# A change to a kernel

A Trainium2 kernel in raw Bass. Each change is traced through the code before it is run; then its result is given, and at the end why.

## The inputs

From the reference program:

~~~python
kernel_name = 'mk_conv_attn_hybrid_d2_conv_nchw128_r2_8d187c'
~~~

The reference program's inputs, by name, type and shape:

~~~text
x: float32 [4, 64, 32, 32]
L0_conv_gamma: float32 [64]
L0_conv_beta: float32 [64]
L0_conv_W_in: float32 [256, 64]
L0_conv_conv_w: float32 [128, 1, 4]
L0_conv_conv_b: float32 [128]
L0_conv_W_x: float32 [36, 128]
L0_conv_W_dt: float32 [128, 4]
L0_conv_b_dt: float32 [128]
L0_conv_A_log: float32 [128, 16]
L0_conv_D_skip: float32 [128]
L0_conv_W_out: float32 [64, 128]
L0_conv_W_p: float32 [64, 64]
L0_conv_b_p: float32 [64]
L0_conv_s1: float32 [1]
L0_conv_s2: float32 [1]
L1_attn_Wq: float32 [64, 64]
L1_attn_Wk: float32 [64, 64]
L1_attn_Wv: float32 [64, 64]
L1_ffn_ffn_w1: float32 [33, 19, 64, 256]
L1_ffn_ffn_b1: float32 [33, 19, 256]
L1_ffn_ffn_w2: float32 [33, 19, 256, 64]
L1_ffn_ffn_b2: float32 [33, 19, 64]
L1_ffn_wq: float32 [33, 19, 64, 64]
L1_ffn_wk: float32 [33, 19, 64, 64]
L1_ffn_wv: float32 [33, 19, 64, 64]
L1_ffn_wo: float32 [33, 19, 64, 64]
L1_ffn_attn_mask: bool [33, 19]
L1_ffn_ffn_mask: bool [33, 19]
~~~

## The kernel

This version passes the check below. Parts that the changes do not touch are left out, as marked.

~~~python
import concourse.bass as bass
from concourse import mybir
from contextlib import ExitStack
FP32 = mybir.dt.float32
BF16 = mybir.dt.bfloat16
I32 = mybir.dt.int32
U32 = mybir.dt.uint32
U8 = mybir.dt.uint8
ALU = mybir.AluOpType
ACT = mybir.ActivationFunctionType
AX = mybir.AxisListType
B, C, L = 4, 64, 1024
DI, NS, DR = 128, 16, 4
NSEQ = 2 * B
NSTEP, NOPS, HID = 33, 19, 256
XW = L + 4
HALF = 512
T2C = 2 * L
VW = 66
EPS = 1e-5
SCALE = float(C) ** -0.5
IDN, PAIR, CEN, MEAN, CAUS, SELV, IOTA, PERM = 0, 128, 256, 384, 512, 640, 672, 744
# ... lines 23 to 38 left out
        def sem(name):
            return ctx.enter_context(nc.semaphore(tag + name))
# ... lines 41 to 58 left out
        for sem, count in counts:
            eng.sem_inc(sem, count)
    def prime_pe(self, pe):
        for sem, count in ((self.q_full, 4), (self.k_full, 4), (self.v_full, 4), (self.s_full, 2 * self.GRP),
                           (self.turned, 4 * self.GRP), (self.o_full, self.GRP)):
            pe.sem_inc(sem, count)
    def prime_act(self, act):
        for sem, count in ((self.q_out, 4), (self.v_act, 2), (self.p_done, 2 * self.GRP), (self.pts_act, 2 * self.GRP), (self.rb_out, self.GRP)):
            act.sem_inc(sem, count)
    def prime_dve(self, dve):
        for sem, count in ((self.k_out, 4), (self.v_dve, 2), (self.nm_done, 2 * self.GRP), (self.pts_dve, 2 * self.GRP),
                           (self.rc_done, self.GRP), (self.o_out, self.GRP)):
# ... lines 71 to 154 left out
    def pe_turn(self, pe, k, g, r):
        nc = self.nc
        pe.wait_ge(self.p_done, 2 * (self.GRP * k + g) + r + 1)
        if g == 0 and r == 0 and not self.causal:
            pe.wait_ge(self.q_out, 4 * k + 4)
            pe.wait_ge(self.k_out, 4 * k + 4)
        for h, (a, m) in enumerate(self.halves(g)):
            if r == 0 and not (self.small(g) and self.small(g - 1)):
                atleast(pe, self.pts_act, self.evacs_done(k, g))
            if r == 0 and self.small(g - 1):
                atleast(pe, self.pts_dve, self.evacs_done(k, g))
            if r == 1 and self.small(g):
                atleast(pe, self.pts_act, self.evacs_done(k, g))
            if r == 1 and not self.small(g):
                pe.wait_ge(self.pts_dve, self.evacs_done(k, g) + len(self.halves(g)))
            o = self.turn_start(g, r)
            for j in range(a, a + m, 128):
                last = nc.tensor.transpose(self.pt[:, o + j:o + j + 128], self.p[g % 2][r][:, j:j + 128],
                                           self.w["cst"][:, IDN:IDN + 128])
            last.then_inc(self.turned, 1)
    def pe_values(self, pe, k, g, early=None):
        nc, p, bank = self.nc, g // 8, (self.ob, self.rb)[g % 2]
# ... lines 177 to 271 left out
        bank = (self.ob, self.rb)[g % 2]
# ... lines 273 to 298 left out
def build_all(nc, w, inp, scr, out):
    ctx = ExitStack()
    with ctx:
        def sb(name, shape, dt=FP32):
# ... lines 303 to 305 left out
        def sem(name):
            return ctx.enter_context(nc.semaphore(name))
        POOLED = (1, 4, 6, 8, 10, 12, 14)
        NP = len(POOLED)
        NHH, NHC, NCC, NDA, NDB, LAG = 4, 3, 4, 3, 2, 3
        LAST, UNITS, SKIP_AT, AHEAD = NSEQ - 1, NS * NSEQ, 8, 1
        u2_all = sb("u2_all", [DI, 2 * L])
        u2 = [u2_all[:, i * L:(i + 1) * L] for i in range(2)]
# ... lines 314 to 318 left out
        dtu = [dtu_all[:, i * L:(i + 1) * L] for i in range(2)]
        yg = [sb(f"yg_{i}", [DI, L]) for i in range(2)]
        bc3 = [sb(f"bc3_{i}", [128, L], BF16) for i in range(2)]
        bcf = sb("bcf", [32, L])
        da = [sb(f"da_{i}", [DI, L]) for i in range(NDA)]
        hh_all = sb("hh_all", [DI, NHH * L])
        hh = [hh_all[:, i * L:(i + 1) * L] for i in range(NHH)]
        hc = [sb(f"hc_{i}", [DI, L]) for i in range(NHC)]
        cc = [sb(f"cc_{i}", [DI, L]) for i in range(NCC)]
        bb = [sb(f"bb_{i}", [DI, L]) for i in range(2 if NP else 0)]
        dbu = [sb(f"dbu_{i}", [DI, L]) for i in range(NDB if NP else 0)]
        ex, rl = sb("ex", [DI, L]), sb("rl", [DI, L])
        pb = [ps(f"pb_{i}", [DI, L]) for i in range(2)]
        px = [ps(f"px_{h}", [128, HALF]) for h in range(2)]
        py = ps("py", [DI, L])
# ... lines 334 to 336 left out
        px_full = [sem(f"px_full{h}") for h in range(2)]
        px_free = [sem(f"px_free{h}") for h in range(2)]
        u_done, hi_done, mid_done, lo_done, bcf_done = (
            sem("u_done"), sem("hi_done"), sem("mid_done"), sem("lo_done"), sem("bcf_done"))
        g_done, d_read, e_done, one_done, lost_done, ln_done, dt_done, dtu_done = (
            sem("g_done"), sem("d_read"), sem("e_done"), sem("one_done"), sem("lost_done"),
            sem("ln_done"), sem("dt_done"), sem("dtu_done"))
        scr_in = sem("scr_in")
        c_in = [sem(f"c_in{i}") for i in range(NCC)]
        bb_in = [sem(f"bb_in{i}") for i in range(2)]
        ident, xs = w["cst"][:, IDN:IDN + 128], w["xs"]
        def half(h):
            return slice(h * HALF, (h + 1) * HALF)
# ... lines 350 to 359 left out
        X, GATE, BC, BHI, BMID, DT, ADD = range(1, 8)
        def full(s, piece):
            if s == 0:
                return {X: 1, DT: 2, ADD: 3}[piece]
# ... lines 364 to 374 stand in the diff
            return full(2 * b + 3, ADD) + 1 if b < B - 1 else full_gate(LAST) + 1
        def freed(s):
            return 1 + 2 * (s - 1) + outs_before(s - 1) if s else 0
        def freed_out(b):
            return freed(2 * b + 3) + 2 if b < B - 1 else freed(NSEQ)
        cst = w["cst"]
        nat = gate[1][:, :].rearrange("p (s c) -> p s c", c=128)
        NCA, NCB, NBC, NO, NP_, NQ, NK, NV = range(8)
        nat2 = da[1][:, 0:512].rearrange("p (s c) -> p s c", c=128)
        win, win_gates = yg[0][:, 0:2 * C].rearrange("p (j c) -> p j c", j=2), yg[0][:, C:3 * C]
        nat_x, nat_dt, conv_w, a_log = da[1][0:DR, 512:640], yg[0][:, 256:260], yg[0][:, 260:264], yg[0][:, 264:280]
        vecs, svec = yg[0][0:6, 384:512], yg[0][0:2, 512:640]
        wdtT = yg[0][0:DR, 640:768]
        wpg, wpT = yg[0][:, 768:896], yg[0][:, 896:1024]
        sval = sb("sval", [2, 1])
        mixed_done, wp_out = sem("mixed_done"), sem("wp_out")
# ... lines 391 to 402 stand in the diff
        x_in = [sem(f"x_in{p}") for p in range(2)]
        scaled, turned, turn_out, s_spread, vec_used = sem("scaled"), sem("turned"), sem("turn_out"), sem("s_spread"), sem("vec_used")
        a_exp, stats_done, aggr_done, pair_done, gn_chain = (
            sem("a_exp"), sem("stats_done"), sem("aggr_done"), sem("pair_done"), sem("gn_chain"))
        gsd_done, grs_done, z0_done, dev_done, sq_done, var_done = (
            sem("gsd_done"), sem("grs_done"), sem("z0_done"), sem("dev_done"), sem("sq_done"), sem("var_done"))
# ... lines 409 to 415 stand in the diff
        xst, vv_at = w["xst"], (B + 2) * XW
        small = gate[0]
        bufs = {"qt": u2_all, "kt": dt_all, "vv": xs[:, vv_at:vv_at + T2C].rearrange("p (g r c) -> p g r c", g=T2C // 128, r=2),
                "p": [[bb[0], bb[1]], [dbu[0], dbu[1]]], "pts": [[da[0], da[1]], [cc[0], cc[1]]],
# ... lines 420 to 436 left out
        def bank(t, h):
            return t[:, h * HALF:(h + 1) * HALF]
# ... lines 439 to 486 left out
        def run(eng, state, attend, feed, select=None):
# ... lines 488 to 521 left out
                    step()
# ... lines 523 to 528 stand in the diff
            if s == 0:
                pe.wait_ge(lo_set, h + 1)
                pe.wait_ge(hi_set, h + 1)
# ... lines 532 to 537 stand in the diff
        def pe_bc(pe, s, h):
            pe.wait_ge(u_done, 2 * s + h + 1)
# ... lines 540 to 552 stand in the diff
        def pe_bc_less_mid(pe, s, h):
            pe.wait_ge(mid_done, 2 * s + h + 1)
            nc.tensor.matmul(bc_at(s, h), w["less"][:, 1, :], bc3[s % 2][:, half(h)], start=False, stop=True,
                             skip_group_check=True).then_inc(px_full[h] if s else bc0_full[h], 1)
        def pe_dt(pe, s, h):
# ... lines 558 to 563 stand in the diff
            pe.wait_ge(ln_done, 2 * s + h + 1)
# ... lines 565 to 571 stand in the diff
                pe.wait_ge(px_free[h], freed(NSEQ))
# ... lines 573 to 575 left out
                last = nc.tensor.matmul(px[h][part(t), :], w["wg"][rows, q % 2, rows], xs[rows, at:at + HALF], start=True, stop=True)
# ... lines 577 to 587 left out
        def pe_sum(pe, u):
            if u < 0:
                return
            q, n = divmod(u, NS)
            pe.wait_ge(hc_done, u + 1)
# ... lines 593 to 603 stand in the diff
                                     start=False, stop=False, skip_group_check=True)
        def pe_out_early(pe, b):
            for h in range(2):
                pe.wait_ge(px_free[h], freed_out(b))
# ... lines 608 to 614 left out
        def pe_out_late(pe, b):
            to = part(b % 2)
            for r in range(2):
                pe.wait_ge(y_free, 2 * (2 * b + 1) + r + 1)
                for s in range(2):
                    for t in range(2):
                        last = nc.tensor.matmul(px[t][to, :], w["wo"][part(t), part(r)], yg[s][part(t), half(r)],
                                                start=False, stop=(r == 1 and s == 1), skip_group_check=True)
                        if r == 1 and s == 1:
# ... lines 624 to 640 stand in the diff
            if n == 2:
                pe.wait_ge(vec_in, 16 * 6)
            if n == 3:
                pe.wait_ge(act_w_in, 16 * 8)
            if n == WDT + 1:
                pe.wait_ge(mixed_done, 7)
            atleast(pe, turn_out, n - 1)
            if n == WDT:
                pe.wait_ge(turn_out, 4)
                nc.tensor.matmul(turn_at(n), nat_x, wdtT, start=True, stop=True).then_inc(turned, 1)
                return
            src, rows, to, _ = turns[n]
            if n == len(turns) - 1:
                pe.wait_ge(s_spread, 2)
# ... lines 655 to 680 stand in the diff
                if c < 2:
                    pe.wait_ge(g_done, 2 * LAST + c + 1)
# ... lines 683 to 693 left out
            nc.tensor.matmul(mid[c], w["wp"][:, :], w["xm2"][:, col(c)], start=True, stop=True).then_inc(map_full, 1)
# ... lines 695 to 701 left out
            nc.tensor.matmul(qk[c][0], w["wq1"][:, :], zq[:, col(c)], start=True, stop=True).then_inc(at.q_full, 1)
            nc.tensor.matmul(qk[c][1], w["wk1"][:, :], zq[:, col(c)], start=True, stop=True).then_inc(at.k_full, 1)
# ... lines 704 to 707 left out
                last = nc.tensor.matmul(v_at[m][:, j * 128:(j + 1) * 128], zq[:, g * 128:(g + 1) * 128], w["wv1"][:, :],
                                        start=True, stop=True)
# ... lines 710 to 809 left out
        def _(pe):
# ... lines 811 to 813 left out
            pe_pair(pe, 0)
            for h in range(2):
# ... lines 816 to 849 stand in the diff
                pe_b(pe, u + 1)
                pe_sum(pe, u - LAG)
                for h in range(2):
                    if q < LAST:
# ... lines 854 to 867 left out
                    if q % 2 == 0 and q > 0:
                        if n == 13 and h == 0:
                            pe_out_early(pe, q // 2 - 1)
                        if n == 14 and h == 0:
# ... lines 872 to 877 stand in the diff
            pe_first_pair(pe, NS)
# ... lines 879 to 949 left out
        def act_x(act, s, h):
            act.wait_ge(px_full[h], full(s, X))
            if s >= 2:
                act.wait_ge(hc_used, 2 * (NS * (s - 2) + SKIP_AT) + 2)
# ... lines 954 to 965 stand in the diff
        def act_lo(act, s, h):
            act.wait_ge(px_full[h], full(s, BMID))
            nc.scalar.activation(bc3[s % 2][96:128, half(h)], px[h][96:128, :], ACT.Copy).then_inc(lo_done, 1)
            act.wait_ge(lo_done, 2 * s + h + 1)
            act.sem_inc(px_free[h], 1)
        def act_dt(act, s, h):
            act.wait_ge(px_full[h], full(s, DT))
            nc.scalar.activation(ex[:, half(h)], px[h][:, :], ACT.Abs, bias=w["bdt"][:, :])
            nc.scalar.activation(rl[:, half(h)], px[h][:, :], ACT.Relu, bias=w["bdt"][:, :]).then_inc(d_read, 1)
        def act_one(act, s, h):
            act.wait_ge(d_read, 2 * s + h + 1)
            nc.scalar.activation(ex[:, half(h)], ex[:, half(h)], ACT.Exp, scale=-1.0).then_inc(e_done, 1)
            act.wait_ge(e_done, 2 * s + h + 1)
            nc.scalar.activation(px[h][:, :], ex[:, half(h)], ACT.Identity, bias=w["mone"][:, :], scale=-1.0).then_inc(one_done, 1)
# ... lines 980 to 991 stand in the diff
            atleast(act, y_free, 2 * (q - 2) + h + 1)
            nc.scalar.activation(gate[q % 2][:, half(h)], px[h][:, :], ACT.Silu).then_inc(g_done, 1)
        def act_exp(act, u):
# ... lines 995 to 1009 left out
                to = da[k % NDA]
# ... lines 1011 to 1016 stand in the diff
            act.sem_inc(px_free[h], 1)
# ... lines 1018 to 1078 left out
        def act_feed(act, k, ka, e, n, b):
            for c in range(NCH):
                for r in range(2):
                    act.wait_ge(z1_full, 4 * (NCH * k + c) + r + 1)
                    if r == 0:
                        act.wait_ge(z2_full, NCH * k + c - 1)
# ... lines 1085 to 1090 stand in the diff
            act.dma_start(nat_x, inp["W_x"][0:DR, :]).then_inc(act_w_in, 16)
            act.dma_start(nat_dt, inp["W_dt"]).then_inc(act_w_in, 16)
            act.preload_act_table_set("natural_log_exp_and_others")
# ... lines 1094 to 1099 left out
            def square(p, h):
                act.wait_ge(dev_done, 2 * p + h + 1)
# ... lines 1102 to 1108 stand in the diff
            def group(p):
                act.wait_ge(gn_chain, 3 * p + 3)
                nc.scalar.activation(gdev[:, p:p + 1], gdev[:, p:p + 1], ACT.Ln, bias=w["eps"][:, :]).then_inc(gsd_done, 1)
                act.wait_ge(gsd_done, p + 1)
                nc.scalar.activation(grs[:, p:p + 1], gdev[:, p:p + 1], ACT.Exp, scale=-0.5).then_inc(grs_done, 1)
            def raised(h):
                act.wait_ge(zn_done, h + 1)
                if h == 0:
                    act.wait_ge(turn_out, 3)
                    act.wait_ge(pad_set, 1)
                nc.scalar.activation(xs[C:128, 4 + h * HALF:4 + (h + 1) * HALF], zn[0][0:C, half(h)], ACT.Identity,
                                     bias=w["bet"][0:C, :], scale=w["gam"][0:C, :]).then_inc(hi_set, 1)
# ... lines 1121 to 1149 stand in the diff
                q, n = divmod(u, NS)
                if u == 0 or n != AHEAD + 1:
# ... lines 1152 to 1154 left out
                for h in range(2):
                    if q < LAST:
# ... lines 1157 to 1169 left out
                        if n == 11 + h:
                            act_dt_out(act, q + 1, h)
                    if n == 2:
# ... lines 1173 to 1178 stand in the diff
                act_q(act, c)
            for r in range(2):
# ... lines 1181 to 1237 left out
        def dve_lost(dve, s, h):
            dve.wait_ge(one_done, 2 * s + h + 1)
            nc.vector.scalar_tensor_tensor(ex[:, half(h)], px[h][:, :], 1.0, ex[:, half(h)],
                                           ALU.add, ALU.add).then_inc(lost_done, 1)
        def dve_dtu(dve, s, h):
# ... lines 1243 to 1258 stand in the diff
            else:
                k = own_count(u)
# ... lines 1261 to 1263 left out
                decay, drive = da[k % NDA], pb[u % 2]
            dve.wait_ge(da_done, u + 1)
            atleast(dve, hc_done, u - NHH + 1)
# ... lines 1267 to 1272 stand in the diff
                    for t in range(2):
                        dve.wait_ge(px_full[t], full_out(q // 2 - 1))
                nc.vector.tensor_tensor(yg[q % 2][:, half(h)], py[:, half(h)], gate[q % 2][:, half(h)], ALU.mult).then_inc(y_free, 1)
        def dve_turned(dve, n):
# ... lines 1277 to 1286 stand in the diff
            here = slice(p, p + 1)
            dve.wait_ge(pair_done, p + 1)
            nc.vector.tensor_tensor(gdev[:, here], mv[:, p, 0:1], pg[p][:, 0:1], ALU.subtract).then_inc(gn_chain, 1)
            nc.vector.tensor_copy(gm[:, here], pg[p][:, 0:1]).then_inc(gn_chain, 1)
            dve.wait_ge(gn_chain, 3 * p + 1)
            nc.vector.scalar_tensor_tensor(gdev[:, here], gdev[:, here], gdev[:, here], pg[p][:, 1:2], ALU.mult, ALU.add).then_inc(gn_chain, 1)
        def dve_normed(dve, p, h):
            dve.wait_ge(grs_done, p + 1)
            dve.wait_ge(gn_chain, 3 * p + 3)
            at = p * L + h * HALF
            nc.vector.tensor_scalar(z0[p][:, half(h)], w["xst"][:, at:at + HALF], gm[:, p:p + 1], grs[:, p:p + 1],
# ... lines 1298 to 1303 stand in the diff
            if h == 0:
                dve.wait_ge(turn_out, 3)
                dve.wait_ge(pad_set, 1)
            nc.vector.tensor_scalar(xs[0:C, 3 + h * HALF:3 + (h + 1) * HALF], zn[0][0:C, half(h)], w["gam"][0:C, :], w["bet"][0:C, :],
                                    ALU.mult, ALU.add).then_inc(lo_set, 1)
# ... lines 1309 to 1320 stand in the diff
            nc.vector.tensor_tensor(mid[c], mid[c], sd_at(c), ALU.mult).then_inc(za_done, 1)
            dve.wait_ge(za_done, c + 1)
            nc.vector.scalar_tensor_tensor(t1[:, col(c)], mid[c], w["bp"][:, :], xst[:, col(c)], ALU.add, ALU.add).then_inc(t1_done, 1)
# ... lines 1324 to 1420 left out
        @block.vector
# ... lines 1422 to 1428 stand in the diff
            dve.wait_ge(win_in, 16 * 3)
            for slot, lo, hi in ((NCA, 3, 2), (NCB, 1, 0)):
# ... lines 1431 to 1469 stand in the diff
                    dve_y(dve, q - 1)
# ... lines 1471 to 1480 stand in the diff
                dve_k(dve, c)
# ... lines 1482 to 1578 left out
        def _(pool):
# ... lines 1580 to 1605 left out
            nc.gpsimd.tensor_scalar(svec, svec, sval[:, :], None, ALU.mult).then_inc(s_spread, 1)
            pool.wait_ge(cst_in, 16)
            nc.gpsimd.tensor_scalar(w["less"][:, 0, :], cst[:, IDN:IDN + 128], -1.0, None, ALU.mult).then_inc(sel_done, 1)
# ... lines 1609 to 1622 stand in the diff
                for i, at in ((0, IDN + C * k), (1, PERM)):
                    for r in range(2):
                        nc.gpsimd.tensor_scalar(w["skip"][rows, i, C * r:C * r + C], cst[rows, at:at + C],
# ... lines 1626 to 1633 stand in the diff
                pool_drive(pool, u + 2)
# ... lines 1635 to 1686 left out
        def sp_b(sp, u):
# ... lines 1688 to 1690 left out
            if n < 3:
                sp.wait_ge(scr_in, 16 * (q + 1))
            atleast(sp, pooled_done, k - 1)
# ... lines 1694 to 1702 stand in the diff
            for i, name in ((0, "conv_b"), (1, "b_dt"), (2, "D_skip")):
                sp.dma_start(vecs[i:i + 1, :], inp[name].rearrange("(a d) -> a d", a=1)).then_inc(vec_in, 16)
            for i, name in ((3, "gamma"), (4, "beta"), (5, "b_p")):
# ... lines 1706 to 1728 stand in the diff
                    sp_scratch(sp, q + 1)
            sp.wait_ge(y_free, 2 * LAST)
# ... lines 1731 to 1760 left out
        for name, shape in scan_only.items():
# ... lines 1762 to 1789 left out
    arrays, inp = {}, {}
# ... lines 1791 to 1802 left out
~~~

## The check

Each version is built for the chip and then run in the instruction-level simulator with its race detector on. The run must end, and the outputs must be finite and agree with the reference within bounds. A version can fail by a data race, a semaphore race, a deadlock, NaN or inf, wrong values, a read of memory that it has not written, or a refusal by the build. The simulator fills memory that was never written with NaN and refuses most reads of bytes that still belong to an earlier tile. The race detector takes semaphore waits and drains, with what follows from them, as order. Queue order serves between TensorE's matmuls and transposes, except in the row-tile case below; on another engine it does not order a compute instruction's write after an earlier compute instruction's read, whatever the distance. It also counts as data races, when nothing orders them, two engines on one PSUM bank and 32-partition quadrant, reads included; two matmuls from different row tiles of one tiling mode into one bank and quadrant; and two Pool instructions in which different Q7 cores both read or both write the same 16 partitions, the cores being counted from each operand's start partition. A wait on an engine's compute instruction covers its earlier compute instructions. Most reads of SBUF or PSUM bytes last written under another tensor's name are refused, padding included.

## Change 1, to the kernel above

~~~diff
--- before.py
+++ after.py
@@ -364,11 +364,6 @@
             return 3 + 7 * (s - 1) + outs_before(s - 1) + piece
         def bc_at(s, h):
             return px[h][:, :] if s else pb[1][:, h * HALF:(h + 1) * HALF]
-        def wait_bc(eng, s, h, piece):
-            if s:
-                eng.wait_ge(px_full[h], full(s, piece))
-            else:
-                eng.wait_ge(bc0_full[h], piece - GATE)
         def full_gate(q):
             return full(q + 1, GATE if q < LAST else X)
         def full_out(b):
@@ -391,12 +386,12 @@
         a_in, bc0_full = sem("a_in"), [sem(f"bc0_full{h}") for h in range(2)]
         stats, mv = sb("stats", [128, 2, 2, 6]), sb("mv", [128, 2, 2])
         gm, gdev, grs = sb("gm", [128, 2]), sb("gdev", [128, 2]), sb("grs", [128, 2])
-        z0, zn = [dbu[p] for p in range(2)], [hh[p] for p in range(2)]
-        sq, sd = [dt[1], u2[1]], [dtu[1], yg[1]]
-        aff = [[hc[0], hc[1]], [dt[1], dtu[1]]]
-        dev_at = [[t[:, h * HALF:(h + 1) * HALF] for h in range(2)] for t in (pb[0], py)]
-        var_at = [[px[h][:, :] for h in range(2)], [pb[0][:, h * HALF:(h + 1) * HALF] for h in range(2)]]
-        pg = [dev_at[p][0][:, 0:2] for p in range(2)]
+        z0, zn = [dbu[0], yg[1]], [hh[0], yg[1]]
+        sq, sd = [dt[1], yg[0]], [dtu[1], yg[0]]
+        aff = [[hc[0], hc[1]], [w["xm2"][:, 0:L], w["xm2"][:, L:T2C]]]
+        var_at = [px[h][:, :] for h in range(2)]
+        dev_at = [[pb[0][:, h * HALF:(h + 1) * HALF] for h in range(2)], var_at]
+        pg = [dev_at[0][p][:, 0:2] for p in range(2)]
         ones_set, pad_set, nat_set = sem("ones_set"), sem("pad_set"), sem("nat_set")
         cst_in, win_in, vec_in, act_w_in, late_in, s_in = (
             sem("cst_in"), sem("win_in"), sem("vec_in"), sem("act_w_in"), sem("late_in"), sem("s_in"))
@@ -409,7 +404,7 @@
         sd_done, rs_done, zn_done, lo_set, hi_set, aff_done = (
             sem("sd_done"), sem("rs_done"), sem("zn_done"), sem("lo_set"), sem("hi_set"), sem("aff_done"))
         xs_in = [sem(f"xs_in{s}") for s in range(NSEQ)]
-        late_turned, late_out, wpg_done, wp_full = sem("late_turned"), sem("late_out"), sem("wpg_done"), sem("wp_full")
+        late_turned, late_out, wp_full = sem("late_turned"), sem("late_out"), sem("wp_full")
         sel_done, small_done, skip_set = sem("sel_done"), sem("small_done"), sem("skip_set")
         def xs_at(s):
             return ((s % 2) * B + s // 2) * XW
@@ -523,6 +518,7 @@
             with eng.If(eng.snap(word_regs[0]) < NSTEP):
                 more()
             return n_steps
+        xd = inp["x"].rearrange("(p r) c h w -> p (r c) (h w)", r=2)
         block = ctx.enter_context(nc.Block())
         def pe_x(pe, s, h):
             atleast(pe, px_free[h], freed(s))
@@ -532,6 +528,10 @@
                 pe.wait_ge(rs_done, h + 1)
             elif h == 0:
                 pe.wait_ge(xs_in[s], 32)
+                if s == 1:
+                    pe.wait_ge(turn_out, WDT + 5)
+            if s == 2:
+                pe.wait_ge(zn_done, 2 + h + 1)
             at = xs_at(s) + h * HALF
             nc.tensor.matmul(px[h][:, :], w["wca"][:, s % 2, :], xs[:, at + 3:at + 3 + HALF], start=True, stop=False)
             nc.tensor.matmul(px[h][:, :], w["wcb"][:, s % 2, :], xs[:, at + 1:at + 1 + HALF], start=False, stop=True).then_inc(px_full[h], 1)
@@ -540,13 +540,13 @@
             if s:
                 pe.wait_ge(g_done, 2 * (s - 1) + h + 1)
             else:
-                pe.wait_ge(turn_out, len(turns))
+                pe.wait_ge(turn_out, WDT)
             nc.tensor.matmul(bc_at(s, h), w["wbc"][:, :], u2[s % 2][:, half(h)], start=True, stop=False,
                              skip_group_check=True).then_inc(px_full[h] if s else bc0_full[h], 1)
         def pe_bc_less_hi(pe, s, h):
             pe.wait_ge(hi_done, 2 * s + h + 1)
             if s == 0:
-                pe.wait_ge(sel_done, 4)
+                pe.wait_ge(sel_done, 3)
             pe.wait_ge(bcf_done, 2 * s + h + 1)
             nc.tensor.matmul(bc_at(s, h), w["less"][:, 0, :], bc3[s % 2][:, half(h)], start=False, stop=False,
                              skip_group_check=True).then_inc(px_full[h] if s else bc0_full[h], 1)
@@ -558,6 +558,8 @@
             pe.wait_ge(u_done, 2 * s + h + 1)
             if s:
                 pe.wait_ge(px_free[h], freed(s) + 1)
+            else:
+                pe.wait_ge(turn_out, WDT + 1)
             nc.tensor.matmul(px[h][:, :], w["wdt"][:, :], u2[s % 2][:, half(h)], start=True, stop=False,
                              skip_group_check=True).then_inc(px_full[h], 1)
         def pe_dt_add(pe, s, h):
@@ -565,7 +567,17 @@
             nc.tensor.matmul(px[h][:, :], ident, ex[:, half(h)], start=False, stop=False, skip_group_check=True)
             nc.tensor.matmul(px[h][:, :], ident, rl[:, half(h)], start=False, stop=True,
                              skip_group_check=True).then_inc(px_full[h], 1)
+        def pe_sum0(pe, h):
+            if h == 0:
+                pe.wait_ge(turn_out, len(turns))
+            pe.wait_ge(d_read, h + 1)
+            nc.tensor.matmul(bank(py, h), ident, rl[:, half(h)], start=True, stop=False, skip_group_check=True)
+        def pe_sum0_lost(pe, h):
+            pe.wait_ge(lost_done, h + 1)
+            nc.tensor.matmul(bank(py, h), ident, ex[:, half(h)], start=False, stop=True, skip_group_check=True).then_inc(px_full[h], 1)
         def pe_gate(pe, q, h):
+            if q == 0:
+                pe.wait_ge(late_out, 1)
             if q < LAST:
                 pe.wait_ge(u_done, 2 * (q + 1) + h + 1)
             else:
@@ -593,11 +605,15 @@
             for r in range(2):
                 if n == 0:
                     atleast(pe, y_free, 2 * (q - 1) + r + 1)
+                if u == 0:
+                    pe.wait_ge(wp_out, 3)
                 for t in range(2):
                     last = nc.tensor.matmul(py[part(t), half(r)], ident[part(r), part(r)], hc[u % NHC][part(r), half(t)],
                                             start=(n == 0), stop=(n == NS - 1), skip_group_check=True)
                 last.then_inc(hc_used, 1)
         def pe_skip(pe, q):
+            if q == 0:
+                pe.wait_ge(sel_done, 5)
             for r in range(2):
                 for t in range(2):
                     nc.tensor.matmul(py[part(t), half(r)], w["dskd"][part(r), part(r)], u2[q % 2][part(r), half(t)],
@@ -624,17 +640,17 @@
                             last.then_inc(px_full[t], 1)
         early = [(nat[:, NCA, :], 128, w["wca"][:, 0, :], 1.0), (nat[:, NCB, :], 128, w["wcb"][:, 0, :], 1.0),
                  (vecs[:, :], 6, w["vcol"][:, 0, :], 1.0), (nat_dt, 128, wdtT, 1.0), (nat[:, NBC, :], 128, w["wbc"][:, :], 1.0)]
-        later = [(win_gates, 128, w["wg"][:, 0, :], 1.0), (nat[:, NO, :], 128, w["wo"][:, :], 1.0),
-                 (svec, 2, w["scol"][:, :], 1.0)]
-        mixed = [(nat2[:, 0, :], 128, w["wca"][:, 1, :], 1.0), (nat2[:, 1, :], 128, w["wcb"][:, 1, :], 1.0),
-                 (nat2[:, 2, :], 128, w["wg"][:, 1, :], 1.0), (nat2[0:6, 3, :], 6, w["vcol"][:, 1, :], 1.0)]
-        late = [(nat[:, NP_, :], wpT), (nat[:, NQ, :], w["wq1"][:, :]), (nat[:, NK, :], w["wk1"][:, :]), (nat[:, NV, :], w["wv1"][:, :])]
+        mixed = [(nat2[0:6, 3, :], 6, w["vcol"][:, 1, :], 1.0),
+                 (nat2[:, 0, :], 128, w["wca"][:, 1, :], 1.0), (nat2[:, 1, :], 128, w["wcb"][:, 1, :], 1.0),
+                 (nat2[:, 2, :], 128, w["wg"][:, 1, :], 1.0)]
+        later = [(svec, 2, w["scol"][:, :], 1.0)]
+        late = [(win_gates, w["wg"][:, 0, :]), (nat[:, NO, :], w["wo"][:, :]), (nat[:, NP_, :], wpT), (nat[:, NQ, :], w["wq1"][:, :]), (nat[:, NK, :], w["wk1"][:, :]), (nat[:, NV, :], w["wv1"][:, :])]
         WDT = len(early)
         turns = early + [None] + mixed + later
         def turn_at(n, shape=(128, 128)):
-            return pb[1][0:shape[0], (n % 2) * HALF:(n % 2) * HALF + shape[1]]
+            return py[0:shape[0], (n % 2) * HALF:(n % 2) * HALF + shape[1]]
         def late_at(n):
-            return pb[0][:, (n % 2) * HALF:(n % 2) * HALF + 128]
+            return py[:, (n % 2) * HALF:(n % 2) * HALF + 128]
         def pe_turn(pe, n):
             if n == 0:
                 pe.wait_ge(scaled, 4)
@@ -655,26 +671,31 @@
             nc.tensor.transpose(turn_at(n, to.shape), src, cst[0:rows, IDN:IDN + rows]).then_inc(turned, 1)
         def pe_pair(pe, p):
             pe.wait_ge(aggr_done, p + 1)
+            if p == 1:
+                pe.wait_ge(zn_done, 2)
             nc.tensor.matmul(pg[p], cst[:, PAIR:PAIR + 128], mv[:, p, :], start=True, stop=True).then_inc(pair_done, 1)
         def pe_dev(pe, p, h):
             pe.wait_ge(z0_done, 2 * p + h + 1)
+            if p == 1:
+                pe.wait_ge(px_free[h], freed(2))
             nc.tensor.matmul(dev_at[p][h], cst[:, CEN:CEN + 128], z0[p][:, half(h)], start=True, stop=True).then_inc(dev_done, 1)
         def pe_var(pe, p, h):
             pe.wait_ge(sq_done, 2 * p + h + 1)
-            if p == 1:
-                pe.wait_ge(wp_out, 2)
-            nc.tensor.matmul(var_at[p][h], cst[:, MEAN:MEAN + 128], sq[p][:, half(h)], start=True, stop=True).then_inc(var_done, 1)
+            nc.tensor.matmul(var_at[h], cst[:, MEAN:MEAN + 128], sq[p][:, half(h)], start=True, stop=True).then_inc(var_done, 1)
+        def pe_again(pe, h):
+            pe.wait_ge(sd_done, 2 + h + 1)
+            nc.tensor.matmul(dev_at[1][h], cst[:, CEN:CEN + 128], z0[1][:, half(h)], start=True, stop=True).then_inc(dev_done, 1)
         def pe_late(pe):
             pe.wait_ge(late_in, 16 * 8)
-            pe.wait_ge(zn_done, 2)
+            pe.wait_ge(dt_done, 2)
             for n, (src, to) in enumerate(late):
                 atleast(pe, late_out, n - 1)
                 nc.tensor.transpose(late_at(n), src, cst[:, IDN:IDN + 128]).then_inc(late_turned, 1)
         def pe_wp(pe):
-            pe.wait_ge(wpg_done, 1)
+            pe.wait_ge(wp_out, 1)
             pe.wait_ge(late_out, len(late))
             nc.tensor.matmul(late_at(0), cst[:, CEN:CEN + 128], wpg, start=True, stop=True)
-            nc.tensor.matmul(pb[0][:, 128:129], wpT, w["bet"][:, :], start=True, stop=True).then_inc(wp_full, 1)
+            nc.tensor.matmul(py[:, 128:129], wpT, w["bet"][:, :], start=True, stop=True).then_inc(wp_full, 1)
         def pe_mid_dev(pe, call, c):
             if call == IN:
                 pe.wait_ge(xm_done, 2 * B * (c // 2 + 1) // 2)
@@ -816,34 +837,28 @@
                 pe_dev(pe, 0, h)
             for n in range(2):
                 pe_turn(pe, n)
-            pe_pair(pe, 1)
             for h in range(2):
                 pe_var(pe, 0, h)
             for n in range(2, WDT + 1):
                 pe_turn(pe, n)
-            for h in range(2):
-                pe_dev(pe, 1, h)
-            for n in range(WDT + 1, WDT + 5):
+            pe_x(pe, 0, 0)
+            for n in range(WDT + 1, WDT + 3):
+                pe_turn(pe, n)
+            pe_x(pe, 0, 1)
+            for n in range(WDT + 3, len(turns)):
                 pe_turn(pe, n)
             for h in range(2):
-                pe_x(pe, 0, h)
-            for n in range(WDT + 5, len(turns)):
-                pe_turn(pe, n)
+                pe_bc(pe, 0, h)
+                pe_dt(pe, 0, h)
+            pe_pair(pe, 1)
             for h in range(2):
-                pe_dt(pe, 0, h)
-            for h in range(2):
-                pe_bc(pe, 0, h)
-            pe_late(pe)
-            pe_wp(pe)
-            for h in range(2):
-                pe_var(pe, 1, h)
-            for h in range(2):
+                pe_sum0(pe, h)
                 pe_bc_less_hi(pe, 0, h)
-            for h in range(2):
-                pe_dt_add(pe, 0, h)
+            pe_sum0_lost(pe, 0)
             for h in range(2):
                 pe_bc_less_mid(pe, 0, h)
-            pe.wait_ge(sel_done, 5)
+            pe_sum0_lost(pe, 1)
+            pe.wait_ge(sel_done, 4)
             pe_b(pe, 0)
             for u in range(UNITS):
                 q, n = divmod(u, NS)
@@ -872,6 +887,17 @@
                             pe_out_late(pe, q // 2 - 1)
                     if n == 5 and h == 0:
                         pe_skip(pe, q)
+                if u == 0:
+                    pe_late(pe)
+                    pe_wp(pe)
+                if q == 0:
+                    for h in range(2):
+                        if n == 13:
+                            pe_dev(pe, 1, h)
+                        if n == 14:
+                            pe_var(pe, 1, h)
+                        if n == 15:
+                            pe_again(pe, h)
                 if q == LAST:
                     pe_first_pair(pe, n)
             pe_qk(pe, 0)
@@ -954,12 +980,11 @@
                 act.wait_ge(dtu_done, 2 * (s - 2) + h + 1)
             nc.scalar.activation(u2[s % 2][:, half(h)], px[h][:, :], ACT.Silu, bias=w["cb"][:, :]).then_inc(u_done, 1)
         def act_hi(act, s, h):
-            wait_bc(act, s, h, BC)
+            act.wait_ge(px_full[h], full(s, BC))
             atleast(act, b_full, own_count(NS * (s - 1)))
-            nc.scalar.activation(bc3[s % 2][:, half(h)], bc_at(s, h), ACT.Copy).then_inc(hi_done, 1)
-            if s:
-                act.wait_ge(scr_in, 16 * s)
-                nc.scalar.activation(bcf[:, half(h)], px[h][0:32, :], ACT.Copy).then_inc(bcf_done, 1)
+            nc.scalar.activation(bc3[s % 2][:, half(h)], px[h][:, :], ACT.Copy).then_inc(hi_done, 1)
+            act.wait_ge(scr_in, 16 * s)
+            nc.scalar.activation(bcf[:, half(h)], px[h][0:32, :], ACT.Copy).then_inc(bcf_done, 1)
         def act_mid(act, s, h):
             act.wait_ge(px_full[h], full(s, BHI))
             nc.scalar.activation(bc3[s % 2][64:128, half(h)], px[h][64:128, :], ACT.Copy).then_inc(mid_done, 1)
@@ -980,12 +1005,26 @@
         def act_ln(act, s, h):
             act.wait_ge(lost_done, 2 * s + h + 1)
             nc.scalar.activation(px[h][:, :], px[h][:, :], ACT.Ln, scale=-1.0).then_inc(ln_done, 1)
+        def act_ln0(act, h):
+            act.wait_ge(lost_done, h + 1)
+            nc.scalar.activation(dt[0][:, half(h)], px[h][:, :], ACT.Ln, scale=-1.0).then_inc(ln_done, 1)
+        def act_late(act, n):
+            act.wait_ge(late_turned, n + 1)
+            nc.scalar.activation(late[n][1], late_at(n), ACT.Copy).then_inc(late_out, 1)
+            if late[n][1] is wpT:
+                act.wait_ge(late_out, n + 1)
+                nc.scalar.activation(wpg, wpT, ACT.Identity, scale=w["gam"][:, :]).then_inc(wp_out, 1)
+        def act_wp(act):
+            act.wait_ge(wp_full, 1)
+            nc.scalar.activation(w["wp"][:, :], late_at(0), ACT.Copy).then_inc(wp_out, 1)
+            nc.scalar.activation(w["bp"][:, :], py[:, 128:129], ACT.Identity, bias=w["vcol"][:, 0, 5:6]).then_inc(wp_out, 1)
+        def act_affine(act, kind):
+            act.wait_ge(zn_done, 4)
+            nc.scalar.activation(aff[1][kind], zn[1][:, :], ACT.Identity, bias=w["vcol"][:, kind, 4:5],
+                                 scale=w["vcol"][:, kind, 3:4]).then_inc(aff_done, 1)
         def act_dt_out(act, s, h):
             act.wait_ge(px_full[h], full(s, ADD))
             atleast(act, scan_done, NS * (s - 1))
-            if s == 1:
-                for v in (4, 6):
-                    act.wait_ge(xs_in[v], 32)
             nc.scalar.activation(dt[s % 2][:, half(h)], px[h][:, :], ACT.Copy).then_inc(dt_done, 1)
         def act_gate(act, q, h):
             act.wait_ge(px_full[h], full_gate(q))
@@ -1011,6 +1050,9 @@
             nc.scalar.activation(to[:, :], dt[q % 2][:, :], ACT.Exp, scale=w["aneg"][:, n:n + 1]).then_inc(da_done, 1)
         def act_out(act, b, h):
             act.wait_ge(px_full[h], full_out(b))
+            if b == 0:
+                for s in range(4, NSEQ):
+                    act.wait_ge(xs_in[s], 32)
             r, at = C * (b % 2), (b // 2) * L + h * HALF
             nc.scalar.activation(w["xm2"][r:r + C, at:at + HALF], px[h][r:r + C, :], ACT.Copy).then_inc(xm_done, 1)
             act.wait_ge(xm_done, 2 * b + h + 1)
@@ -1085,6 +1127,7 @@
                     nc.scalar.activation(zh[c % 2][r][0], bank(pb[r], 0), ACT.Relu, bias=b1[:, 0:1]).then_inc(zh_act, 1)
         @block.scalar
         def _(act):
+            act.dma_start(w["xst"][:, HALF:L], xd[0, :, HALF:L]).then_inc(x_in[0], 16)
             act.dma_start(cst[:, :], inp["consts"]).then_inc(cst_in, 16)
             for row in (0, 64, 96, 32):
                 act.dma_start(nat[row:row + 32, NBC, :], inp["W_x"][DR:DR + 32, :]).then_inc(act_w_in, 16)
@@ -1102,7 +1145,7 @@
                 nc.scalar.activation(sq[p][:, half(h)], dev_at[p][h], ACT.Square).then_inc(sq_done, 1)
             def log(p, h):
                 act.wait_ge(var_done, 2 * p + h + 1)
-                nc.scalar.activation(sd[p][:, half(h)], var_at[p][h], ACT.Ln, bias=w["eps"][:, :]).then_inc(sd_done, 1)
+                nc.scalar.activation(sd[p][:, half(h)], var_at[h], ACT.Ln, bias=w["eps"][:, :]).then_inc(sd_done, 1)
             def inverse(p, h):
                 act.wait_ge(sd_done, 2 * p + h + 1)
                 nc.scalar.activation(sd[p][:, half(h)], sd[p][:, half(h)], ACT.Exp, scale=-0.5).then_inc(rs_done, 1)
@@ -1121,29 +1164,24 @@
             group(0)
             for h in range(2):
                 square(0, h)
-            group(1)
+            act.wait_ge(a_in, 16)
+            nc.scalar.activation(w["aneg"][:, :], a_log, ACT.Exp).then_inc(a_exp, 1)
             for h in range(2):
                 log(0, h)
                 inverse(0, h)
-            for h in range(2):
-                raised(h)
-            for h in range(2):
-                square(1, h)
-            act.wait_ge(a_in, 16)
-            nc.scalar.activation(w["aneg"][:, :], a_log, ACT.Exp).then_inc(a_exp, 1)
+            raised(0)
+            act.preload_act_table_set("silu_and_others")
+            raised(1)
             for h in range(2):
                 act_x(act, 0, h)
-            act.preload_act_table_set("exp_and_others")
-            for piece in (act_dt, act_one, act_hi, act_ln):
-                for h in range(2):
-                    piece(act, 0, h)
-            for h in range(2):
-                log(1, h)
-            act.preload_act_table_set("exp_and_others")
-            for h in range(2):
-                inverse(1, h)
-            for h in range(2):
-                act_dt_out(act, 0, h)
+            act.preload_act_table_set("natural_log_exp_and_others")
+            act_dt(act, 0, 0)
+            act_one(act, 0, 0)
+            act_dt(act, 0, 1)
+            act_ln0(act, 0)
+            act_one(act, 0, 1)
+            act_ln0(act, 1)
+            act.wait_ge(dt_done, 2)
             act.wait_ge(small_done, 1)
             act_exp(act, 0)
             for u in range(UNITS):
@@ -1173,6 +1211,24 @@
                         act_gate(act, q, h)
                     if q % 2 == 0 and q > 0 and n == 15:
                         act_out(act, q // 2 - 1, h)
+                if n == 2 and q < LAST:
+                    act.preload_act_table_set("natural_log_exp_and_others")
+                if u == 0:
+                    group(1)
+                    for i in range(len(late)):
+                        act_late(act, i)
+                    act_wp(act)
+                if u == 14:
+                    for h in range(2):
+                        square(1, h)
+                if u == 15:
+                    for h in range(2):
+                        log(1, h)
+                    for h in range(2):
+                        inverse(1, h)
+                if u == NS + 3:
+                    for kind in range(2):
+                        act_affine(act, kind)
                 if q == LAST:
                     act_first_pair(act, n)
             for c in range(2):
@@ -1243,16 +1299,19 @@
             dve.wait_ge(dt_done, 2 * s + h + 1)
             if s >= 2:
                 dve.wait_ge(pooled_done, NP * (s - 1))
-            if s == 1:
-                for v in (5, 7):
-                    dve.wait_ge(xs_in[v], 32)
-            nc.vector.tensor_tensor(dtu[s % 2][:, half(h)], px[h][:, :], u2[s % 2][:, half(h)], ALU.mult).then_inc(dtu_done, 1)
+            nc.vector.tensor_tensor(dtu[s % 2][:, half(h)], px[h][:, :] if s else dt[0][:, half(h)], u2[s % 2][:, half(h)], ALU.mult).then_inc(dtu_done, 1)
             dve.wait_ge(dtu_done, 2 * s + h + 1)
             dve.sem_inc(px_free[h], 1)
+        def dve_dt0(dve, h):
+            dve.wait_ge(px_full[h], full(0, ADD))
+            dve.wait_ge(ln_done, h + 1)
+            nc.vector.tensor_tensor(dt[0][:, half(h)], bank(py, h), dt[0][:, half(h)], ALU.add).then_inc(dt_done, 1)
         def dve_unit(dve, u):
             q, n = divmod(u, NS)
             if n == 0:
                 dve.wait_ge(dtu_done, 2 * q + 2)
+            if u == 0:
+                dve.wait_ge(aff_done, 2)
             if pooled(u):
                 dve.wait_ge(pooled_done, pool_count(u) + 1)
                 decay, drive = pb[u % 2], dbu[pool_count(u) % NDB]
@@ -1267,6 +1326,8 @@
             nc.vector.tensor_tensor_scan(hh[u % NHH][:, :], decay[:, :], drive[:, :], 0.0,
                                          ALU.mult, ALU.add).then_inc(scan_done, 1)
         def dve_y(dve, q):
+            if q == 1:
+                dve.wait_ge(aff_done, 4)
             for h in range(2):
                 dve.wait_ge(hc_used, 2 * NS * (q + 1) - 1 + h)
                 if q >= 2 and h == 0:
@@ -1277,10 +1338,11 @@
             to, by = (w["wdt"][:, :], 1.0) if n == WDT else turns[n][2:]
             dve.wait_ge(turned, n + 1)
             nc.vector.tensor_scalar(to, turn_at(n, to.shape), by, None, ALU.mult).then_inc(turn_out, 1)
-        def dve_stats(dve, p):
-            dve.wait_ge(x_in[p], 16)
-            for h in range(2):
-                nc.vector.bn_stats(stats[:, p, h, :], w["xst"][:, p * L + h * HALF:p * L + (h + 1) * HALF]).then_inc(stats_done, 1)
+        def dve_stats(dve, p, h):
+            if h == 0 or p == 0:
+                dve.wait_ge(x_in[p], 16 if p else 32)
+            nc.vector.bn_stats(stats[:, p, h, :], w["xst"][:, p * L + h * HALF:p * L + (h + 1) * HALF]).then_inc(stats_done, 1)
+        def dve_aggr(dve, p):
             dve.wait_ge(stats_done, 2 * p + 2)
             nc.vector.bn_aggr(mv[:, p, :], stats[:, p, :, :].rearrange("p h s -> p (h s)")).then_inc(aggr_done, 1)
         def dve_group(dve, p):
@@ -1298,6 +1360,8 @@
                                     ALU.subtract, ALU.mult).then_inc(z0_done, 1)
         def dve_zn(dve, p, h):
             dve.wait_ge(rs_done, 2 * p + h + 1)
+            if p == 1:
+                dve.wait_ge(dev_done, 4 + h + 1)
             nc.vector.tensor_tensor(zn[p][:, half(h)], dev_at[p][h], sd[p][:, half(h)], ALU.mult).then_inc(zn_done, 1)
         def dve_lowered(dve, h):
             dve.wait_ge(zn_done, h + 1)
@@ -1309,12 +1373,6 @@
         def dve_copied(dve, to, src, ready, done):
             dve.wait_ge(*ready)
             nc.vector.tensor_copy(to, src).then_inc(done, 1)
-        def dve_late(dve, n):
-            dve.wait_ge(late_turned, n + 1)
-            nc.vector.tensor_copy(late[n][1], late_at(n)).then_inc(late_out, 1)
-            if n == 0:
-                dve.wait_ge(late_out, 1)
-                nc.vector.tensor_scalar(wpg, wpT, w["gam"][:, :], None, ALU.mult).then_inc(wpg_done, 1)
         def dve_t1(dve, c):
             dve.wait_ge(ln_rs, nth(IN, c) + 1)
             dve.wait_ge(map_full, c + 1)
@@ -1422,7 +1480,9 @@
         def _(dve):
             ea.prime_dve(dve)
             ea.prime(dve, (h_ffn, NCH), (zh_dve, 2 * NCH))
-            dve_stats(dve, 0)
+            for h in range(2):
+                dve_stats(dve, 0, h)
+            dve_aggr(dve, 0)
             dve_group(dve, 0)
             for h in range(2):
                 dve_normed(dve, 0, h)
@@ -1431,39 +1491,36 @@
                 for part, tap in ((0, lo), (1, hi)):
                     nc.vector.tensor_scalar(nat[:, slot, C * part:C * part + C], win[:, 0, :],
                                             conv_w[:, tap:tap + 1], None, ALU.mult).then_inc(scaled, 1)
-            dve_stats(dve, 1)
             for n in range(2):
                 dve_turned(dve, n)
-            dve_group(dve, 1)
-            for n in range(2, WDT + 1):
+            dve_stats(dve, 1, 0)
+            for n in range(2, 4):
                 dve_turned(dve, n)
-            for h in range(2):
-                dve_normed(dve, 1, h)
             for h in range(2):
                 dve_zn(dve, 0, h)
                 dve_lowered(dve, h)
-            for n in range(WDT + 1, WDT + 5):
+            for n in range(4, WDT + 3):
                 dve_turned(dve, n)
-            for n in range(WDT + 5, len(turns)):
+            dve_stats(dve, 1, 1)
+            dve_aggr(dve, 1)
+            for n in range(WDT + 3, len(turns)):
                 dve_turned(dve, n)
-            for n in range(len(late)):
-                dve_late(dve, n)
-            dve.wait_ge(wp_full, 1)
-            nc.vector.tensor_copy(w["wp"][:, :], late_at(0)).then_inc(wp_out, 1)
-            nc.vector.tensor_tensor(w["bp"][:, :], w["vcol"][:, 0, 5:6], pb[0][:, 128:129], ALU.add).then_inc(wp_out, 1)
             dve.wait_ge(a_exp, 1)
             nc.vector.tensor_scalar(w["aneg"][:, :], w["aneg"][:, :], -1.0, None, ALU.mult).then_inc(small_done, 1)
             for h in range(2):
-                dve_lost(dve, 0, h)
-            for h in range(2):
-                dve_copied(dve, bcf[:, half(h)], bc_at(0, h)[0:32, :], (hi_done, h + 1), bcf_done)
-            for h in range(2):
-                dve_copied(dve, bc3[0][64:128, half(h)], bc_at(0, h)[64:128, :], (bc0_full[h], 2), mid_done)
-            for h in range(2):
-                dve_zn(dve, 1, h)
-                dve_copied(dve, bc3[0][96:128, half(h)], bc_at(0, h)[96:128, :], (bc0_full[h], 3), lo_done)
-            for h in range(2):
-                dve_dtu(dve, 0, h)
+                dve_copied(dve, bc3[0][:, half(h)], bc_at(0, h), (bc0_full[h], 1), hi_done)
+                dve_copied(dve, bcf[:, half(h)], bc_at(0, h)[0:32, :], (bc0_full[h], 1), bcf_done)
+            dve_group(dve, 1)
+            dve_copied(dve, bc3[0][64:128, half(0)], bc_at(0, 0)[64:128, :], (bc0_full[0], 2), mid_done)
+            dve_lost(dve, 0, 0)
+            dve_copied(dve, bc3[0][64:128, half(1)], bc_at(0, 1)[64:128, :], (bc0_full[1], 2), mid_done)
+            dve_copied(dve, bc3[0][96:128, half(0)], bc_at(0, 0)[96:128, :], (bc0_full[0], 3), lo_done)
+            dve_dt0(dve, 0)
+            dve_dtu(dve, 0, 0)
+            dve_lost(dve, 0, 1)
+            dve_copied(dve, bc3[0][96:128, half(1)], bc_at(0, 1)[96:128, :], (bc0_full[1], 3), lo_done)
+            dve_dt0(dve, 1)
+            dve_dtu(dve, 0, 1)
             for u in range(UNITS):
                 q, n = divmod(u, NS)
                 if n == LAG and q > 0:
@@ -1471,10 +1528,14 @@
                 dve_unit(dve, u)
                 for h in range(2):
                     if q < LAST:
+                        if u == 4:
+                            dve_normed(dve, 1, h)
                         if n == 9 + h:
                             dve_lost(dve, q + 1, h)
                         if n == 11 + h:
                             dve_dtu(dve, q + 1, h)
+                    if u == NS - 1:
+                        dve_zn(dve, 1, h)
                 if q == LAST:
                     dve_first_pair(dve, n)
             for c in range(2):
@@ -1609,14 +1670,11 @@
             nc.gpsimd.tensor_scalar(w["less"][:, 1, 0:96], cst[:, IDN:IDN + 96], 0.0, None, ALU.mult).then_inc(sel_done, 1)
             nc.gpsimd.tensor_scalar(w["less"][:, 1, 96:128], cst[:, IDN + 96:IDN + 128], -1.0, None, ALU.mult).then_inc(sel_done, 1)
             nc.gpsimd.tensor_copy(w["sel"][:, :, :], cst[:, SELV:SELV + NS].unsqueeze(2).broadcast_to((128, NS, 128))).then_inc(sel_done, 1)
-            def affine(p, kind):
-                if kind and p == 0:
-                    pool.wait_ge(turn_out, WDT + 5)
-                pool.wait_ge(zn_done, 2 * p + 2)
-                nc.gpsimd.tensor_scalar(aff[p][kind][:, :], zn[p][:, :], w["vcol"][:, kind, 3:4], w["vcol"][:, kind, 4:5],
+            for kind in range(2):
+                pool.wait_ge(zn_done, 2)
+                pool.wait_ge(turn_out, WDT + 2 if kind else 3)
+                nc.gpsimd.tensor_scalar(aff[0][kind][:, :], zn[0][:, :], w["vcol"][:, kind, 3:4], w["vcol"][:, kind, 4:5],
                                         ALU.mult, ALU.add).then_inc(aff_done, 1)
-            affine(0, 1)
-            affine(0, 0)
             pool.wait_ge(turn_out, len(turns))
             for k in range(2):
                 rows = slice(C * k, C * k + C)
@@ -1626,8 +1684,6 @@
                                                 w["scol"][rows, i:i + 1], None, ALU.mult).then_inc(skip_set, 1)
                 pool.wait_ge(skip_set, 4 * k + 4)
             nc.gpsimd.tensor_scalar(w["dskd"][:, :], cst[:, IDN:IDN + 128], w["dsk"][:, :], None, ALU.mult).then_inc(sel_done, 1)
-            affine(1, 0)
-            affine(1, 1)
             for u in range(2):
                 pool_drive(pool, u)
             for u in range(UNITS):
@@ -1694,9 +1750,7 @@
             sp.dma_start(bb[k % 2][:, :], scr[q % 2, n:n + 1, :].broadcast_to((128, L))).then_inc(bb_in[k % 2], 16)
         @block.sync
         def _(sp):
-            xd = inp["x"].rearrange("(p r) c h w -> p (r c) (h w)", r=2)
-            for p in range(2):
-                sp.dma_start(w["xst"][:, p * L:(p + 1) * L], xd[p, :, :]).then_inc(x_in[p], 16)
+            sp.dma_start(w["xst"][:, 0:HALF], xd[0, :, 0:HALF]).then_inc(x_in[0], 16)
             sp.dma_start(win, inp["W_in"].rearrange("(j d) c -> d j c", j=2)).then_inc(win_in, 16)
             sp.dma_start(yg[0][:, 2 * C:3 * C], inp["W_in"][DI:2 * DI, :]).then_inc(win_in, 16)
             sp.dma_start(conv_w, inp["conv_w"].rearrange("d a k -> d (a k)")).then_inc(win_in, 16)
@@ -1706,23 +1760,23 @@
                 sp.dma_start(vecs[i:i + 1, :].rearrange("a (r c) -> a r c", r=2),
                              inp[name].rearrange("(a r c) -> a r c", a=1, r=1).broadcast_to((1, 2, C))).then_inc(vec_in, 16)
             sp.dma_start(a_log, inp["A_log"]).then_inc(a_in, 16)
+            sp.dma_start(w["xst"][:, L:T2C], xd[1, :, :]).then_inc(x_in[1], 16)
             def spread(s):
                 b, kind = s // 2, s % 2
                 p, rows = b // 2, slice(C * (b % 2), C * (b % 2) + C)
-                sp.wait_ge(aff_done, 2 * p + (1 if kind != p else 2))
+                sp.wait_ge(aff_done, 2 * p + kind + 1)
                 sp.wait_ge(pad_set, 1)
                 sp.dma_start(xs[0:C, xs_at(s) + 3:xs_at(s) + 3 + L], aff[p][kind][rows, :]).then_inc(xs_in[s], 16)
                 sp.dma_start(xs[C:128, xs_at(s) + 4:xs_at(s) + 4 + L], aff[p][kind][rows, :]).then_inc(xs_in[s], 16)
-            for s in (1, 3, 2):
+            for s in (2, 1, 3):
                 spread(s)
             sp_scratch(sp, 0)
             for u in range(3):
                 sp_b(sp, u)
             for u in range(UNITS):
                 q, n = divmod(u, NS)
-                if u == 4:
-                    for s in range(4, NSEQ):
-                        spread(s)
+                if NS + 8 <= u < NS + 12:
+                    spread(u - NS - 4)
                 sp_c(sp, u)
                 sp_b(sp, u + 3)
                 if n == 8 and q < LAST:
~~~

### Trace

1. Hunks in order.
- `wait_bc` goes.
- `z0`, `zn`, `sq`, `sd`, `aff`, `dev_at`, `var_at`, `pg` are remapped: pair 1 uses yg[0], yg[1], px, xm2 and, for `pg`, pb[0].
- `wpg_done` goes. `xd` moves up.
- `pe_x`, `pe_bc`, `pe_dt`, `pe_sum`, `pe_skip` and `pe_gate` change waits.
- `pe_sum0`, `pe_sum0_lost`, `act_ln0` and `dve_dt0` form dt of sequence 0 through py.
- The turn lists are reordered; turns and late turns move from pb to py.
- Late copies and wp/bp move to ACT; the second affine moves from Pool to ACT.
- Pair 1 normalisation moves into u=0, 4, 13, 14, 15; affine to u=19; spreads to u=24..27.
- x of pair 0 arrives in halves on two queues.

2. Turn indices. early is 0..4, WDT=5, mixed 6..9, svec 10, so `len(turns)` is 11. `wbc` is index 4, and `pe_bc` waits 5. `wdt` is index 5, and `pe_dt` waits 6. vcol[1] is index 6, and Pool waits WDT+2=7. wca[1], wcb[1] and wg[1] are 7..9, and `pe_x(1)` waits 10. wg[0] is late[0], and `pe_gate` waits `late_out` 1. Every index is covered.

3. Start-up interleave, tried for a deadlock. PE runs dev(0), turns 0,1, var(0), turns 2..5, x(0,0). Turn 5 needs `turn_out` 4, which DVE gives before its zn(0). zn needs rs_done, from ACT log after var(0), already issued. `lowered` and `raised` need turn_out 3. Turn 6 needs turn_out 5, and DVE takes turn 4 after zn. No cycle. x(0,h) overwrites px[h], which held the variance; its printed wait `rs_done, h + 1` covers log's read.

4. Pair(1). `pg[1]` is pb[0][:,512:514], the old dev_at[0][1]. Readers were square(0,1) and zn(0,1); `zn_done, 2` covers both. The next writer of pb[0] is pe_b(0). DVE's group(1) read precedes dve_lost(0,1), and PE waits `lost_done` 2 in `pe_sum0_lost(pe, 1)`, so it is ordered.

5. Is dt of sequence 0 still right? Before, px = ln, then plus ex plus rl. Now py = rl + ex, dt[0] = ln(-px), and DVE adds them. It is the same sum. DVE takes one PSUM and one SBUF operand, legal. px_full: X 1, DT 2, and sum0_lost gives 3 = ADD. X of s=1 is 3+0+0+1=4, agreeing.

6. The interleave of that part. ACT: dt0, one0, dt1, ln0(0), one1, ln0(1). PE: sum0(0) needs d_read 1, less_hi(0), sum0(1) needs d_read 2, less_hi(1), lost(0), mid(0), mid(1), lost(1). DVE: hi and bcf copies, group(1), mid0 (bc0_full[0] 2), lost0 (one_done 1), mid1 (bc0_full[1] 2), lo0 (3), dt0(0) (px_full 3, ln_done 1), dtu, lost1, lo1, dt0(1). PE mid(1) needs mid_done 2, before lo0. ln0(0) needs lost_done 1. Nothing circles. less_hi needs less[0], the first sel_done increment, and less[1] is complete at 3; the wait of 3 holds.

7. py banks. Turns use banks n%2; sum0(0) waits turn_out 11, so DVE has read both. Late turns wait `dt_done, 2`, which follows both dve_dt0 reads. pe_sum for u=0 waits `wp_out, 3`: wpg 1, wp 2, bp 3, all on ACT after its reads. The two pe_wp matmuls share bank 0, both start=True on disjoint columns. The Trainium skill's PSUM page says the start clears bits and not data, so the first result stays.

8. pb[1] held bc of s=0. ACT's first exp into pb[1] (u=1, pooled) follows `act.wait_ge(dt_done, 2)`, and dt0(1) stands after the last lo copy on DVE. Ordered.

9. Late at u=0. PE waits for ACT's late copies; ACT first runs group(1), needing gn_chain 6, given before dt. late_in and act_w_in cover the `nat` sources, and `scaled` covers win_gates. Where pe_gate(0) is called is left out. act_gate stands at n == 2; a PE call at n ≥ 1 is after pe_late. Placement at n=0 is not shown.

10. Pair 1. normed at u=4 writes yg[1], needing grs_done 2 from u=0. dev at n=13 waits px_free[h] ≥ freed(2)=3. Increments: dtu(0) 1, act_lo(1) 2, dtu(1) 3, the last at DVE n=11, 12. dtu waits dt_done, so ACT's copy from px is covered. X of s=2 waits zn_done 3+h, protecting px until zn has read.

11. Chain: dev_done 3,4; square into yg[0]; var overwrites px[h] after sq_done; log overwrites yg[0] after var_done; again after sd_done 3+h raises dev_done to 5,6, and zn waits 4+h+1. zn writes yg[1], which `pe_again` reads; that same wait orders it. Engine trips: DVE scans 13..15 need ACT exps, PE b's and Pool's work issued before these blocks; the waits always point to the same or an earlier trip.

12. Does square damage yg[0] contents? win was read by DVE and Pool, whose results went to waited turns; gates, vecs and svec were read by waited turns; a_log's exp is followed through a_exp, DVE, dt_done. wpT and wpg are read by pe_wp, and ACT waited wp_full. Clear.

13. dve_y(0) at u=19 rewrites yg[0], which zn(1) read on DVE. Queue order does not serve there. The drive of own unit 18 reuses pb[0], freed by scan 16, which follows zn; its wait lines are left out, though such a wait must exist for that reuse. dve_y(1) waits `aff_done, 4` before rewriting yg[1].

14. aff_done: Pool 1,2 in kind order; ACT 3,4 after zn_done 4, and DVE unit 0 waited 2 before. spread waits 2p+kind+1: s=2→1, s=1,3→2, s=4,6→3, s=5,7→4. Trips u=24..27 give s=4..7. act_out(0) waits xs_in[4..7] before writing xm2. Reuse of hc[0], hc[1] after spreads 1..3 rests on Pool lines not printed, with the mapping unchanged.

15. Mixed producers: dt_done, hi_done, mid_done, lo_done and ln_done. The s=0 increments on DVE precede ACT's s=1 ones through dt_done 2. x_in[0] from two queues is waited at the full 32; the skill's DMA page says only the full count shows landing. Silu, then natural_log_exp, are preloaded before their users; group(1) runs under the latter.

16. No fault stands. The riskiest access is px reused for pair 1 deviation, closed by `pe.wait_ge(px_free[h], freed(2))` and `pe.wait_ge(zn_done, 2 + h + 1)`. What remains is unprinted placement of pe_gate and the waits of step 13. The forecast is a pass.

Verdict before the run: it passes the check (chance of passing: 77 in 100).

### Result

The version passed the check.

## Why change 1 passed

A near version failed with a data race:

~~~text
PsumBankConflict: PSUM bank conflict (core 0): DVE READ(px_0) and the earlier Activation READ(px_0) both use PSUM bank 4, partitions 0-31, and nothing orders them: the earlier instruction is Activation instruction #28 and engine DVE is only synchronized with Activation instructions through #27.
Prior Instruction I-4948 : ACT Activation wait:S[one_done]>=1 out=[dt.float32@dt_all_set:[[2048, 128], [1, 512]]] in=[dt.float32@px_0_set:[[512, 128], [1, 512]], 0, -1, 0] func=ActivationFunctionType.Ln  update:S[ln_done]++1
[cut]
~~~

From that version to this one:

~~~diff
--- before.py
+++ after.py
@@ -1007,5 +1007,5 @@
             nc.scalar.activation(px[h][:, :], px[h][:, :], ACT.Ln, scale=-1.0).then_inc(ln_done, 1)
         def act_ln0(act, h):
-            act.wait_ge(one_done, h + 1)
+            act.wait_ge(lost_done, h + 1)
             nc.scalar.activation(dt[0][:, half(h)], px[h][:, :], ACT.Ln, scale=-1.0).then_inc(ln_done, 1)
         def act_late(act, n):
@@ -1176,8 +1176,10 @@
                 act_x(act, 0, h)
             act.preload_act_table_set("natural_log_exp_and_others")
-            for h in range(2):
-                act_dt(act, 0, h)
-                act_one(act, 0, h)
-                act_ln0(act, h)
+            act_dt(act, 0, 0)
+            act_one(act, 0, 0)
+            act_dt(act, 0, 1)
+            act_ln0(act, 0)
+            act_one(act, 0, 1)
+            act_ln0(act, 1)
             act.wait_ge(dt_done, 2)
             act.wait_ge(small_done, 1)
@@ -1309,4 +1311,6 @@
             if n == 0:
                 dve.wait_ge(dtu_done, 2 * q + 2)
+            if u == 0:
+                dve.wait_ge(aff_done, 2)
             if pooled(u):
                 dve.wait_ge(pooled_done, pool_count(u) + 1)
~~~

The tightest place is `px[h]` for sequence 0. After `act_one` raises `one_done`, two engines read that bank. `dve_lost` takes `px[h][:, :]` as an input, and the new `act_ln0` takes it for Ln into `dt[0]`. Neither writes it, so no data dependence orders them. The rule comes from the message and from the Trainium skill's PSUM page: two engines on one bank and quadrant conflict, reads against reads included.

`act.wait_ge(lost_done, h + 1)` in `act_ln0` orders them, because DVE raises `lost_done` when its read completes.

The near version waited on `one_done, h + 1` there. Its message shows this: I-4948, an Activation Ln with `wait:S[one_done]>=1`, reads px_0 into dt_all while a DVE READ(px_0) is synchronized with Activation only through #27. The DVE reader is not named; it is likely `dve_lost` for h = 0.

The changed ACT call order puts `act_dt(act, 0, 1)` before `act_ln0(act, 0)`; the wait alone supplies the order. The added `aff_done, 2` wait guards another place: Pool reads `zn[0]`, which is `hh[0]`, before scan 0 overwrites it. The near version lacked this wait too, but its message reports only the `px` bank, so no run shown isolates its absence.

On a chip. No chip run of this version is shown, and a pass in the simulator leaves that open.

The trace in hindsight. The forecast was right. Step 6 holds the deciding line, "ln0(0) needs lost_done 1", but uses it only to rule out a cycle; the two reads of one bank were never tested, and step 16 ranks another `px` access as riskiest.
Step 15 is false in "Mixed producers: dt_done, hi_done, mid_done, lo_done and ln_done": both `act_ln0` and `act_ln` raise `ln_done` on ACT, so it has one producer, and `bcf_done` is a mixed one left off the list.
Steps 9, 13 and 14 rest on left-out lines: the place of `pe_gate`, the wait behind "must exist", and Pool's reuse of `hc`. The pass settles these for the simulator.

To carry over. When a change makes a second engine read a PSUM bank directly, where it used to write there or wait for the other reader, check that a completion wait orders the two reads by bank and quadrant; waiting on their common producer is not enough.
